# A change to a kernel

A Trainium2 kernel in raw Bass. Each change is traced through the code before it is run; then its result is given, and at the end why.

## The inputs

The reference program's inputs, by name, type and shape:

~~~text
dense_ctx: float32 [512, 16]
ids: int32 [512, 32]
tbl_0: float32 [1000, 16]
tbl_1: float32 [1250, 16]
tbl_2: float32 [1000, 16]
tbl_3: float32 [125000, 16]
tbl_4: float32 [1000, 16]
tbl_5: float32 [1000, 16]
tbl_6: float32 [125000, 16]
tbl_7: float32 [12500, 16]
tbl_8: float32 [1250, 16]
tbl_9: float32 [1000, 16]
tbl_10: float32 [12500, 16]
tbl_11: float32 [125000, 16]
tbl_12: float32 [1000, 16]
tbl_13: float32 [12500, 16]
tbl_14: float32 [12500, 16]
tbl_15: float32 [12500, 16]
tbl_16: float32 [12500, 16]
tbl_17: float32 [1250, 16]
tbl_18: float32 [1000, 16]
tbl_19: float32 [1250, 16]
tbl_20: float32 [1000, 16]
tbl_21: float32 [1250, 16]
tbl_22: float32 [125000, 16]
tbl_23: float32 [1000, 16]
tbl_24: float32 [1000, 16]
tbl_25: float32 [1000, 16]
tbl_26: float32 [1250, 16]
tbl_27: float32 [12500, 16]
tbl_28: float32 [12500, 16]
tbl_29: float32 [12500, 16]
tbl_30: float32 [1250, 16]
tbl_31: float32 [125000, 16]
W_top1: float32 [272, 512]
b_top1: float32 [512]
W_top2: float32 [512, 256]
b_top2: float32 [256]
W_top3: float32 [256, 1]
L0_rec_W0: float32 [128, 1024]
L0_rec_b0: float32 [128]
L0_rec_W1: float32 [128, 2048]
L0_rec_b1: float32 [128]
L0_rec_W2: float32 [128, 2048]
L0_rec_b2: float32 [128]
~~~

## The kernel

This version passes the check below. Parts that the changes do not touch are left out, as marked.

~~~python
from contextlib import ExitStack
from dataclasses import dataclass
import concourse.bass as bass
from concourse import mybir
P = 128
FIELDS, EMBED, BATCH = 32, 16, 512
HALF = 64
ROWS = 32
CHUNKS = BATCH // ROWS
N = ROWS * EMBED
GATHERS = FIELDS * ROWS // P
GROUP = 4
TILES = FIELDS * HALF // P
GROUPS = TILES // GROUP
ROT = FIELDS // 2
# ... lines 16 to 22 stand in the diff
I32 = mybir.dt.int32
U32 = mybir.dt.uint32
ALU = mybir.AluOpType
ACT = mybir.ActivationFunctionType
AX = mybir.AxisListType
assert N == 512 and TILES == 16 and GROUPS == 4
@dataclass(frozen=True)
class Pair:
    layer: int
# ... lines 32 to 35 left out
    by: str
    count: int
    split: int
@dataclass(frozen=True)
class Step:
    layer: int
    chunk: int
    k: int
    group: int
    pairs: tuple
    def by(self, *engines):
# ... lines 47 to 92 stand in the diff
        def psum(name):
            return ctx.enter_context(nc.psum_tensor(name, [P, N], F32))
        def sem(name):
            return ctx.enter_context(nc.semaphore(name))
        x_dram = nc.dram_tensor("x_scratch", (CHUNKS, 2 * FIELDS, N), F32, kind="Internal").ap()
        idx = sb("idx", [P, CHUNKS * GATHERS], I32)
        row0 = sb("row0", [P, CHUNKS * GATHERS], I32)
        rows_all = sb("rows_all", [P, CHUNKS * GATHERS], I32)
# ... lines 101 to 107 stand in the diff
        z = sb("z", [P, Z_SLOTS, GROUP, N])
        z_high = sb("z_high", [P, PAIR_SLOTS, 2, N], F32R)
        z_low = sb("z_low", [P, PAIR_SLOTS, 2, N], F32R)
        zl_full = sb("zl_full", [P, N])
        zl_high = sb("zl_high", [P, N], F32R)
        zl_parts = sb("zl_parts", [P, N], F32R)
        w_direct = sb("w_direct", [P, 2 * TILES, P])
        w_high = sb("w_high", [P, GROUP, P], F32R)
        w_low = sb("w_low", [P, GROUP, P], F32R)
        wl_high = sb("wl_high", [P, P], F32R)
        wl_parts = sb("wl_parts", [P, P], F32R)
        columns = sb("columns", [P, 11])
        bias, bt1, bt2, wt3 = columns[:, 0:3], columns[:, 3:7], columns[:, 7:9], columns[:, 9:11]
        kept01 = sb("kept01", [P, 2, N])
        kept2 = sb("kept2", [P, N])
        sum01 = sb("sum01", [P, BATCH])
        sum2 = sb("sum2", [P, BATCH])
        dense_rows = sb("dense_rows", [P, BATCH // P, COPIES, EMBED])
        dense_high = sb("dense_high", [COPIES * EMBED, BATCH], F32R)
        dense_parts = sb("dense_parts", [COPIES * EMBED, BATCH], F32R)
        result = sb("result", [P, BATCH // P])
        wt1_high = sb("wt1_high", [P, 2, N], F32R)
        wt1_low = sb("wt1_low", [P, 2, N], F32R)
        wd_high = sb("wd_high", [COPIES * EMBED, N], F32R)
        wd_parts = sb("wd_parts", [COPIES * EMBED, N], F32R)
        wt2_high = sb("wt2_high", [P, 2 * N], F32R)
# ... lines 134 to 139 stand in the diff
        wt2 = flat(x_pair[:, 0, 8:10, :])
        wd = x_pair[0:COPIES * EMBED, 0, 10, :]
        sum01_high, sum01_low = zl_high[:], zl_parts[:]
        sum2_high, sum2_low = z_high[:, 0, 0], z_low[:, 0, 0]
        hid1_high, hid1_low = [parts[:, 1:3].rearrange("p s i n -> p (s i) n") for parts in (z_high, z_low)]
        acc = [psum("acc0"), psum("acc1"), psum("acc2")]
        h1 = psum("h1")
        h2 = [psum("h2_even"), psum("h2_odd")]
        x_bank = psum("x_bank")
        spare = psum("spare")
# ... lines 150 to 155 stand in the diff
        rows_made = sem("rows_made")
        sym_made, w_rounded, w_ready = sem("sym_made"), sem("w_rounded"), sem("w_ready")
# ... lines 158 to 168 stand in the diff
        h_ready = [sem("h1_ready"), sem("h2_ready")]
        kept_out = [sem("kept0_out"), sem("kept1_out"), sem("kept2_out")]
        sum01_made, sum2_made = sem("sum01_made"), sem("sum2_made")
        top1_done, hid1_made, hid1_rounded, hid1_ready = (sem("top1_done"), sem("hid1_made"), sem("hid1_rounded"),
                                                          sem("hid1_ready"))
        top2_done, hid2_ready, top3_done = sem("top2_done"), sem("hid2_ready"), sem("top3_done")
        top_rounded, top_split, sum_rounded, sum_split = (sem("top_rounded"), sem("top_split"), sem("sum_rounded"),
                                                          sem("sum_split"))
        half_result, result_ready, out_stored = sem("half_result"), sem("result_ready"), sem("out_stored")
        def slot_of(pair):
            return pair.split % PAIR_SLOTS
        def products_of(pair):
# ... lines 181 to 245 stand in the diff
        @block.gpsimd
        def _(pool):
            def gather(c, j):
                rows = rows_all[:, c * GATHERS + j:c * GATHERS + j + 1]
                pool.indirect_dma_start(
                    gathered[:, c % X_SLOTS, j, :], None, table,
                    bass.IndirectOffsetOnAxis(ap=rows.bitcast(U32), axis=0),
                ).then_inc(gather_done[c % X_SLOTS], 16)
            pool.wait_ge(rows_made, 1)
# ... lines 255 to 273 stand in the diff
            nc.vector.tensor_tensor(rows_all[:], idx[:], row0[:], ALU.add).then_inc(rows_made, 1)
            dve.wait_ge(w0_here, 16)
            nc.vector.tensor_tensor(flat(w_sym), flat(w0[:, 0:GROUP]), flat(w0[:, GROUP:2 * GROUP]),
                                    ALU.add).then_inc(sym_made, 1)
            dve.wait_ge(w_rounded, 1)
            nc.vector.tensor_tensor(flat(w_low[:]), flat(w_sym), flat(w_high[:]).bitcast(F32),
                                    ALU.subtract).then_inc(w_ready, 1)
            dve.wait_ge(small_here, 16 * SMALL)
            dve.wait_ge(w_rounded, 2)
            nc.vector.scalar_tensor_tensor(out=wl_parts[:], in0=wl_high[:].bitcast(F32), scalar=signs[:, 1:2],
                                           in1=w0[:, 2 * GROUP], op0=ALU.mult, op1=ALU.add).then_inc(w_ready, 1)
            def free_slot(step):
                if step.group < Z_SLOTS:
                    return
                before = BY_GROUP[step.group - Z_SLOTS]
                for by, left in (("tensor", direct_used), ("pool", low_pool), ("vector", low_dve)):
                    pairs = before.by(by)
                    if pairs:
                        dve.wait_ge(left, pairs[-1].count + 1)
            def products0(step):
                dve.wait_ge(x0_here, X0_LOADS * 16 * step.chunk)
                nc.vector.tensor_tensor(z[:, step.group % Z_SLOTS], x_rep[:].unsqueeze(1).to_broadcast([P, GROUP, N]),
                                        x_rot[:], ALU.mult).then_inc(z_made, 1)
# ... lines 297 to 307 stand in the diff
                                            x_pair[:, chunk % 2, GROUP * k + first:GROUP * k + end, :],
                                            ALU.mult).then_inc(z_made if end == GROUP else first_made, 1)
            def low_part(pair):
                dve.wait_ge(high_made, pair.split + 1)
                nc.vector.tensor_tensor(z_low[:, slot_of(pair)], products_of(pair),
                                        z_high[:, slot_of(pair)].bitcast(F32), ALU.subtract).then_inc(low_dve, 1)
            def square_parts(chunk):
                dve.wait_ge(last_high, chunk + 1)
                nc.vector.scalar_tensor_tensor(out=zl_parts[:], in0=zl_high[:].bitcast(F32), scalar=signs[:, 0:1],
                                               in1=zl_full[:], op0=ALU.mult, op1=ALU.add).then_inc(last_parts, 1)
# ... lines 318 to 352 stand in the diff
            dve.wait_ge(top_rounded, 1)
            nc.vector.scalar_tensor_tensor(out=wd_parts[:], in0=wd_high[:].bitcast(F32),
                                           scalar=signs[0:COPIES * EMBED, 3:4],
                                           in1=wd, op0=ALU.mult, op1=ALU.add).then_inc(top_split, 1)
            split_top(top_rounded, 2, wt1, wt1_high[:], wt1_low[:], top_split)
            split_top(sum_rounded, 1, sum01[:], sum01_high, sum01_low, top_split)
            split_top(top_rounded, 3, wt2, wt2_high[:], wt2_low[:], top_split)
            sum_components(CHUNKS - 1, kept2[:], sum2, kept_out[2], sum2_made)
            split_top(sum_rounded, 2, sum2[:], sum2_high, sum2_low, sum_split)
            for m in range(4):
                split_top(hid1_rounded, m + 1, hid1[:, m, :], hid1_high[:, m, :], hid1_low[:, m, :], hid1_ready)
            dve.wait_ge(top3_done, 1)
            nc.vector.tensor_copy(result[:], out_bank[0][:, 0:BATCH // P]).then_inc(half_result, 1)
            dve.wait_ge(half_result, 1)
            nc.vector.tensor_tensor(result[:], out_bank[1][:, 0:BATCH // P], result[:],
# ... lines 368 to 373 stand in the diff
            for dst, src in smalls:
# ... lines 375 to 385 stand in the diff
                nc.scalar.activation(z_high[:, slot_of(pair)], products_of(pair), ACT.Copy).then_inc(high_made, 1)
            def squares(chunk):
                if chunk:
# ... lines 389 to 395 stand in the diff
            def relu(dst, layer, half=None):
                rows = slice(None) if half is None else slice(HALF * half, HALF * (half + 1))
# ... lines 398 to 404 stand in the diff
                if layer == 2:
                    if chunk:
                        act.wait_ge(sum2_made, chunk)
                    relu(kept2[:], 2).then_inc(kept_out[2], 1)
                    return
                if layer == 0:
                    if chunk:
                        wait_made(act, STEPS[1, chunk - 1, GROUPS - 1])
                    if chunk >= 2:
                        act.wait_ge(sum01_made, chunk - 1)
                elif chunk >= 2:
                    wait_made(act, STEPS[2, chunk - 2, GROUPS - 1])
                h = h1 if layer == 0 else h2[chunk % 2]
                relu(h[0:HALF, :], layer, 1)
                relu(h[HALF:P, :], layer, 1).then_inc(h_ready[layer], 1)
                relu(kept01[HALF * layer:HALF * (layer + 1), chunk % 2], layer, 0).then_inc(kept_out[layer], 1)
# ... lines 421 to 451 stand in the diff
            act.wait_ge(sum01_made, CHUNKS)
            nc.scalar.activation(sum01_high, sum01[:], ACT.Copy).then_inc(sum_rounded, 1)
            layer_out(2, CHUNKS - 1)
            act.wait_ge(sum2_made, CHUNKS)
            nc.scalar.activation(sum2_high, sum2[:], ACT.Copy).then_inc(sum_rounded, 1)
            for m in range(4):
                act.wait_ge(top1_done, m + 1)
                nc.scalar.activation(hid1[:, m, :], top_bank[m][:], ACT.Relu,
                                     bias=bt1[:, m:m + 1]).then_inc(hid1_made, 1)
                act.wait_ge(hid1_made, m + 1)
                nc.scalar.activation(hid1_high[:, m, :], hid1[:, m, :], ACT.Copy).then_inc(hid1_rounded, 1)
            for m in range(2):
                act.wait_ge(top2_done, m + 1)
# ... lines 465 to 476 stand in the diff
            def unsplit(pair, step):
# ... lines 478 to 484 stand in the diff
                first = TILES * (pair.layer - 1) + GROUP * pair.k + 2 * pair.i
                for i in range(2):
                    op = nc.tensor.matmul(acc[pair.layer][:], w_direct[:, first + i], products_of(pair)[:, i],
                                          start=i == 0 and pair is OPENS[pair.layer, pair.chunk],
                                          stop=i == 1 and pair is CLOSES[pair.layer, pair.chunk])
                op.then_inc(direct_used, 1)
            def split(pair):
                open_bank(pair)
                slot = slot_of(pair)
                pe.wait_ge(low_dve if pair.by == "vector" else low_pool, pair.count + 1)
                for part, (w, zs) in enumerate(((w_high, z_high), (w_low, z_high), (w_high, z_low))):
                    for i in range(2):
                        op = nc.tensor.matmul(acc[0][:], w[:, 2 * pair.i + i], zs[:, slot, i],
                                              start=part == i == 0 and pair is OPENS[pair.layer, pair.chunk],
                                              stop=part == 2 and i == 1 and pair is CLOSES[pair.layer, pair.chunk])
                    if pair.i == 1 and part == 0:
                        pe.wait_ge(last_parts, pair.chunk + 1)
                        nc.tensor.matmul(acc[0][:], wl_parts[:], zl_parts[:], start=False, stop=False)
                op.then_inc(pairs_used, 1)
            def three_products(bank, w, cols, x, start, stop):
# ... lines 505 to 533 stand in the diff
                cols = slice(m * P, (m + 1) * P)
                nc.tensor.matmul(top_bank[m][:], wd_parts[:, cols], dense_parts[:], start=True, stop=False)
                three_products(top_bank[m], (wt1_high[:, 0], wt1_low[:, 0]), cols, (sum01_high, sum01_low),
                               False, False)
            pe.wait_ge(sum_split, 1)
            for m in range(4):
                three_products(top_bank[m], (wt1_high[:, 1], wt1_low[:, 1]), slice(m * P, (m + 1) * P),
                               (sum2_high, sum2_low), False, True).then_inc(top1_done, 1)
            pe.wait_ge(top_split, 4)
            for k in range(4):
                pe.wait_ge(hid1_ready, k + 1)
                for m in range(2):
                    first = k * 2 * P + m * P
                    op = three_products(acc[m], (wt2_high, wt2_low), slice(first, first + P),
# ... lines 548 to 550 left out
            for k in range(2):
                pe.wait_ge(hid2_ready, k + 1)
                for m in range(4):
                    rows = hid2[:, k, :].rearrange("p (b m) -> p m b", m=4)[:, m, :]
                    op = nc.tensor.matmul(out_bank[k][:, m:m + 1], rows, wt3[:, k:k + 1], start=True, stop=True)
            op.then_inc(top3_done, 1)
def kernel(**inputs):
    import concourse.bacc as bacc
    import numpy as np
    from concourse.bass_utils import run_bass_kernel_spmd
# ... lines 561 to 567 stand in the diff
    signs[2 * EMBED:COPIES * EMBED, 2] = -1.0
    signs[1 * EMBED:2 * EMBED, 3] = -1.0
    arrays = {
# ... lines 571 to 576 stand in the diff
    }
    w0 = np.asarray(inputs["L0_rec_W0"]).reshape(P, FIELDS, FIELDS)
    f = np.arange(FIELDS)[:, None, None]
    other = (f + 1 + np.arange(ROT).reshape(1, GROUP, GROUP).transpose(0, 2, 1)) % FIELDS
    tall = w0[:, other, f].copy()
    tall[:, :, GROUP - 1, GROUP - 1] = 0.0
    square = np.zeros((P, FIELDS, GROUP, 1), np.float32)
    square[:, :, 0:3, 0] = w0[:, f[:, :, 0], f[:, :, 0]]
    arrays["W0"] = np.concatenate([w0[:, f, other], tall, square], axis=3).transpose(1, 2, 3, 0).reshape(P, -1)
    for i in (1, 2):
        w = np.asarray(inputs[f"L0_rec_W{i}"]).reshape(P, 2, TILES, HALF)
        arrays[f"W{i}"] = w.transpose(1, 3, 2, 0).reshape(P, -1)
    for name in ("W_top1", "W_top2"):
        arrays[name] = np.asarray(inputs[name])
    per_row = [inputs[name] for name in ("L0_rec_b0", "L0_rec_b1", "L0_rec_b2", "b_top1", "b_top2", "W_top3")]
    arrays["columns"] = np.concatenate([np.asarray(a).reshape(-1, P) for a in per_row], axis=0).T
    arrays = {f"in_{name}": np.ascontiguousarray(a) for name, a in arrays.items()}
    nc = bacc.Bacc("TRN2", target_bir_lowering=False, num_devices=1)
# ... lines 595 to 600 stand in the diff
~~~

## The check

Each version is built for the chip and then run in the instruction-level simulator with its race detector on. The run must end, and the outputs must be finite and agree with the reference within bounds. A version can fail by a data race, a semaphore race, a deadlock, NaN or inf, wrong values, a read of memory that it has not written, or a refusal by the build. The simulator fills memory that was never written with NaN and refuses most reads of bytes that still belong to an earlier tile.

## Change 1, to the kernel above

~~~diff
--- before.py
+++ after.py
@@ -16,7 +16,7 @@
 COPIES = 3
 Z_SLOTS, PAIR_SLOTS, X_SLOTS = 5, 3, 4
 X0_LOADS, SMALL, TOPS = GROUP + 1, 2, COPIES + 2
-BUSY = 12
+BUSY, BUSY_FROM = 24, 4
 AHEAD = 3
 F32 = mybir.dt.float32
 F32R = mybir.dt.float32r
@@ -47,46 +47,45 @@
         return [pair for pair in self.pairs if pair.by in engines]
 TURN = ((1, 0), (2, 0), (1, 1), (2, 1), (0, 0), (1, 2), (1, 3), (2, 2), (2, 3))
 OF = {0: 1, 1: 0, 2: -1}
-def hands(c, layer, k):
-    if layer == 0:
-        return ("vector", "vector") if c < 0 else ("pool", "pool")
-    return "tensor", "tensor"
+FIRST = ([(1, 0, k) for k in range(GROUPS)] + [(2, 0, 0), (0, 1, 0)] + [(2, 0, k) for k in range(1, GROUPS)]
+         + [(1, 1, 0), (1, 1, 1), (0, 2, 0), (1, 1, 2), (1, 1, 3)])
+def hands(layer, chunk):
+    return ("pool", "pool") if layer == 0 and chunk else ("tensor", "tensor")
 def plan():
     counts = {"group": 0, "tensor": 0, "vector": 0, "pool": 0, "split": 0}
-    def step(c, layer, chunk, k):
+    def step(layer, chunk, k):
         pairs = []
-        for i, by in enumerate(hands(c, layer, k)):
+        for i, by in enumerate(hands(layer, chunk)):
             pairs.append(Pair(layer, chunk, k, i, counts["group"], by, counts[by], counts["split"]))
             counts[by] += 1
             counts["split"] += by != "tensor"
         counts["group"] += 1
         return Step(layer, chunk, k, pairs[0].group, tuple(pairs))
-    start = step(-1, 0, 0, 0)
-    iterations = [[step(c, layer, c + OF[layer], k) for layer, k in TURN if 0 <= c + OF[layer] < CHUNKS]
-                  for c in range(CHUNKS + 1)]
-    return start, iterations
+    start = step(0, 0, 0)
+    order = FIRST + [(layer, c + OF[layer], k) for c in range(2, CHUNKS + 1) for layer, k in TURN
+                     if c + OF[layer] < CHUNKS]
+    return start, [step(*of) for of in order]
 START, PLAN = plan()
-STEPS = {(step.layer, step.chunk, step.k): step for steps in PLAN for step in steps} | {(0, 0, 0): START}
+STEPS = {(step.layer, step.chunk, step.k): step for step in PLAN} | {(0, 0, 0): START}
 BY_GROUP = {step.group: step for step in STEPS.values()}
+PLACE = {(step.layer, step.chunk, step.k): n for n, step in enumerate(PLAN)}
+RELU2, SUM01, SUM2 = 3, 1, 4
 def behind():
-    places = [(c, n) for c, steps in enumerate(PLAN) for n in range(len(steps))]
-    due = {place: [] for place in [*places, "left"]}
-    for at, (c, n) in enumerate(places):
-        for pair in PLAN[c][n].by("vector", "pool"):
-            after = at + (2 if pair.layer == 0 else 1)
-            due[places[after] if after < len(places) else "left"].append(pair)
+    due = {n: [] for n in range(len(PLAN) + 2)}
+    for n, step in enumerate(PLAN):
+        for pair in step.by("vector", "pool"):
+            due[n + (2 if pair.layer == 0 else 1)].append(pair)
     return due
 BEHIND = behind()
 ORDER = list(START.pairs)
-for c, steps in enumerate(PLAN):
-    for n, step in enumerate(steps):
-        ORDER += step.by("tensor") + BEHIND[c, n]
-ORDER += BEHIND["left"]
+for n, step in enumerate(PLAN):
+    ORDER += step.by("tensor") + BEHIND[n]
 OPENS = {(pair.layer, pair.chunk): pair for pair in reversed(ORDER)}
 CLOSES = {(pair.layer, pair.chunk): pair for pair in ORDER}
+assert not BEHIND[len(PLAN)] and not BEHIND[len(PLAN) + 1]
 def flat(tiles):
     return tiles.rearrange("p t o -> p (t o)")
-def dlrm_tower(nc, idx_in, row0_in, ident_in, signs_in, columns_in, table, dense, w0_in, w12_in, w_top1, w_top2, out):
+def dlrm_tower(nc, idx_in, row0_in, ident_in, sel_in, signs_in, columns_in, table, dense, w0_in, w12_in, w_top1, w_top2, out):
     with ExitStack() as ctx:
         def sb(name, shape, dt=F32):
             return ctx.enter_context(nc.sbuf_tensor(name, shape, dt))
@@ -101,7 +100,6 @@
         ident = sb("ident", [P, P])
         signs = sb("signs", [P, 4])
         gathered = sb("gathered", [P, X_SLOTS, GATHERS, EMBED])
-        x_t = sb("x_t", [P, 2, P])
         x_pair = sb("x_pair", [P, 2, TILES, N])
         x_rep = sb("x_rep", [P, N])
         x_rot = sb("x_rot", [P, GROUP, N])
@@ -134,6 +132,8 @@
         wt2_low = sb("wt2_low", [P, 2 * N], F32R)
         w0 = z[:, 2].rearrange("p t n -> p (t n)")[:, 0:(2 * GROUP + 1) * P].rearrange("p (t o) -> p t o", o=P)
         w_sym = z[:, 3].rearrange("p t n -> p (t n)")[:, 0:GROUP * P].rearrange("p (t o) -> p t o", o=P)
+        x_first = x_rot[0:FIELDS, 0, :]
+        sel = x_rot[0:FIELDS, 1:3].rearrange("p t n -> p (t n)")[:, 0:X0_LOADS * P].rearrange("p (t o) -> p t o", o=P)
         hid1 = x_pair[:, 0, 0:4, :]
         hid2 = x_pair[:, 0, 4:6, :]
         wt1 = x_pair[:, 0, 6:8, :]
@@ -150,6 +150,7 @@
         dense_bank = spare
         out_bank = [acc[2], h1]
         top_bank = [h1, h2[0], x_bank, spare]
+        rep_bank, rot_bank = x_bank, [acc[1], acc[2], h2[0], h2[1]]
         idx_here, w0_here = sem("idx_here"), sem("w0_here")
         w12_here = [sem("w1_here"), sem("w2_here")]
         ident_here, small_here, top_here = sem("ident_here"), sem("small_here"), sem("top_here")
@@ -158,11 +159,13 @@
         dense_rounded = sem("dense_rounded")
         dense_here, dense_turned, dense_ready = sem("dense_here"), sem("dense_turned"), sem("dense_ready")
         gather_done = [sem(f"gather_{s}") for s in range(X_SLOTS)]
-        x_turned, x_copied, x0_here = sem("x_turned"), sem("x_copied"), sem("x0_here")
+        first_here, sel_here, x0_here = sem("first_here"), sem("sel_here"), sem("x0_here")
+        spread, first_copied = sem("spread"), sem("first_copied")
         x_stored = [sem("x_stored_even"), sem("x_stored_odd")]
-        start_here = [sem(f"start_here_{j}") for j in range(GROUP + 1)]
+        first_pair_here = [sem(f"first_pair_here_{k}") for k in range(GROUPS)]
         xp_here = [[sem(f"xp_here_{b}_{k}") for k in range(GROUPS)] for b in range(2)]
-        start_made, z_made, first_made = sem("start_made"), sem("z_made"), sem("first_made")
+        start_made, start_done = sem("start_made"), sem("start_done")
+        z_made, first_made = sem("z_made"), sem("first_made")
         last_made, last_high, last_parts = sem("last_made"), sem("last_high"), sem("last_parts")
         high_made, low_dve, low_pool = sem("high_made"), sem("low_dve"), sem("low_pool")
         pairs_used, direct_used = sem("pairs_used"), sem("direct_used")
@@ -181,65 +184,61 @@
             return z[:, pair.group % Z_SLOTS, 2 * pair.i:2 * pair.i + 2]
         def wait_made(eng, step):
             eng.wait_ge(z_made, step.group)
+        def store_x(eng, c):
+            eng.wait_ge(gather_done[c % X_SLOTS], 16 * GATHERS * (c // X_SLOTS + 1))
+            for half in range(2):
+                rows = x_dram[c, half * FIELDS:(half + 1) * FIELDS, :]
+                eng.dma_start(rows.rearrange("f (q n) -> (f q) n", q=GROUP),
+                              gathered[:, c % X_SLOTS].rearrange("p j e -> p (j e)")).then_inc(x_stored[c % 2], 16)
+        def load_x0(eng, c):
+            eng.wait_ge(x_stored[c % 2], 32 * (c // 2 + 1))
+            x = x_dram[c]
+            eng.dma_start(x_rep[:], x[0:FIELDS].unsqueeze(1).to_broadcast([FIELDS, GROUP, N])).then_inc(x0_here, 16)
+            for j in range(GROUP):
+                rotated = bass.AP(x.tensor, x.offset + (1 + GROUP * j) * N, [[N, FIELDS], [N, GROUP], [1, N]])
+                eng.dma_start(x_rot[:, j, :], rotated).then_inc(x0_here, 16)
         block = ctx.enter_context(nc.Block())
         @block.sync
         def _(sp):
             sp.dma_start(idx[:], idx_in).then_inc(idx_here, 16)
             sp.dma_start(row0[:], row0_in).then_inc(idx_here, 16)
             sp.dma_start(flat(w0), w0_in).then_inc(w0_here, 16)
-            for layer in range(2):
-                sp.dma_start(flat(w_direct[:, layer * TILES:(layer + 1) * TILES]), w12_in[layer]).then_inc(
-                    w12_here[layer], 16)
-            def store_x(c):
-                sp.wait_ge(x_copied, c + 1)
-                for half in range(2):
-                    rows = x_dram[c, half * FIELDS:(half + 1) * FIELDS, :]
-                    sp.dma_start(rows.rearrange("(q j) (e b) -> (j e) q b", j=GATHERS, b=ROWS),
-                                 x_t[:, c % 2].rearrange("p (q b) -> p q b", b=ROWS)).then_inc(x_stored[c % 2], 16)
-            def load_x0(c):
-                sp.wait_ge(x_stored[c % 2], 32 * (c // 2 + 1))
-                x = x_dram[c]
-                here = start_here if c == 0 else [x0_here] * X0_LOADS
-                sp.dma_start(x_rep[:], x[0:FIELDS].unsqueeze(1).to_broadcast([FIELDS, GROUP, N])).then_inc(here[0], 16)
-                for j in range(GROUP):
-                    rotated = bass.AP(x.tensor, x.offset + (1 + GROUP * j) * N, [[N, FIELDS], [N, GROUP], [1, N]])
-                    sp.dma_start(x_rot[:, j, :], rotated).then_inc(here[1 + j], 16)
+            sp.dma_start(flat(w_direct[:, 0:TILES]), w12_in[0]).then_inc(w12_here[0], 16)
             def load_pair(c, k):
                 for a in range(2):
                     rows = x_dram[c, ROT * a + GROUP * k:ROT * a + GROUP * (k + 1), :]
                     sp.dma_start(x_pair[HALF * a:HALF * (a + 1), c % 2, GROUP * k:GROUP * (k + 1), :],
                                  rows.unsqueeze(0).to_broadcast([HALF, GROUP, N])).then_inc(xp_here[c % 2][k], 16)
-            store_x(0)
-            load_x0(0)
-            for k in range(2):
-                load_pair(0, k)
-            store_x(1)
-            sp.wait_ge(start_made, GROUP)
-            sp.wait_ge(last_made, 1)
-            load_x0(1)
-            for k in range(2, GROUPS):
-                load_pair(0, k)
+            sp.wait_ge(gather_done[0], 16 * GATHERS)
+            sp.dma_start(x_first, gathered[:, 0].rearrange("p j e -> p (j e)")).then_inc(first_here, 16)
+            store_x(sp, 0)
+            sp.wait_ge(x_stored[0], 32)
+            x = x_dram[0]
+            for t in range(TILES):
+                both = bass.AP(x.tensor, x.offset + t * N, [[ROT * N, 2], [0, HALF], [1, N]])
+                sp.dma_start(x_pair[:, 0, t, :], both).then_inc(first_pair_here[t // GROUP], 16)
+            sp.dma_start(flat(w_direct[:, TILES:2 * TILES]), w12_in[1]).then_inc(w12_here[1], 16)
+            sp.wait_ge(x_stored[1], 32)
             for k in range(GROUPS):
                 load_pair(1, k)
-            for c, steps in enumerate(PLAN):
-                if c + 2 < CHUNKS:
-                    store_x(c + 2)
-                for step in steps:
-                    if step.layer == 0 and c + 2 < CHUNKS:
-                        wait_made(sp, step)
-                        sp.wait_ge(last_made, c + 2)
-                        load_x0(c + 2)
-                    if step.layer == 2 and c + 1 < CHUNKS:
-                        wait_made(sp, step)
-                        load_pair(c + 1, step.k)
-                if c == CHUNKS - 1:
-                    wait_made(sp, steps[-1])
-                    tops = [(wd[EMBED * i:EMBED * (i + 1)], w_top1[2 * P:, :]) for i in range(COPIES)] + [
-                        (wt1, w_top1[0:2 * P, :].rearrange("(k p) n -> p k n", p=P)),
-                        (wt2.rearrange("p (k n) -> p k n", k=4), w_top2.rearrange("(k p) n -> p k n", p=P))]
-                    assert len(tops) == TOPS
-                    for dst, src in tops:
-                        sp.dma_start(dst, src).then_inc(top_here, 16)
+            for step in PLAN:
+                if step.layer == 1 and step.k == 0 and step.chunk + 2 < CHUNKS:
+                    store_x(sp, step.chunk + 2)
+                if step.layer == 0 and step.chunk + 1 < CHUNKS:
+                    wait_made(sp, step)
+                    sp.wait_ge(last_made, step.chunk + 1)
+                    load_x0(sp, step.chunk + 1)
+                if step.layer == 2 and step.chunk + 2 < CHUNKS:
+                    wait_made(sp, step)
+                    load_pair(step.chunk + 2, step.k)
+            wait_made(sp, STEPS[1, CHUNKS - 1, GROUPS - 1])
+            wait_made(sp, STEPS[2, CHUNKS - 2, GROUPS - 1])
+            tops = [(wd[EMBED * i:EMBED * (i + 1)], w_top1[2 * P:, :]) for i in range(COPIES)] + [
+                (wt1, w_top1[0:2 * P, :].rearrange("(k p) n -> p k n", p=P)),
+                (wt2.rearrange("p (k n) -> p k n", k=4), w_top2.rearrange("(k p) n -> p k n", p=P))]
+            assert len(tops) == TOPS
+            for dst, src in tops:
+                sp.dma_start(dst, src).then_inc(top_here, 16)
             sp.wait_ge(result_ready, 1)
             sp.dma_start(out.rearrange("(p m) o -> p (m o)", p=P), result[:]).then_inc(out_stored, 16)
             sp.wait_ge(out_stored, 16)
@@ -255,19 +254,21 @@
             for c in range(AHEAD):
                 for j in range(GATHERS):
                     gather(c, j)
-            for c, steps in enumerate(PLAN):
-                ahead = c + AHEAD
-                if X_SLOTS <= ahead < CHUNKS:
-                    pool.wait_ge(x_turned, ahead - X_SLOTS + 1)
-                for n, step in enumerate(steps):
-                    for pair in step.by("pool"):
-                        pool.wait_ge(high_made, pair.split + 1)
-                        nc.gpsimd.tensor_tensor(z_low[:, slot_of(pair)], products_of(pair),
-                                                z_high[:, slot_of(pair)].bitcast(F32),
-                                                ALU.subtract).then_inc(low_pool, 1)
-                    if n == 0 and ahead < CHUNKS:
-                        for j in range(GATHERS):
-                            gather(ahead, j)
+            for step in PLAN:
+                for pair in step.by("pool"):
+                    pool.wait_ge(high_made, pair.split + 1)
+                    nc.gpsimd.tensor_tensor(z_low[:, slot_of(pair)], products_of(pair),
+                                            z_high[:, slot_of(pair)].bitcast(F32),
+                                            ALU.subtract).then_inc(low_pool, 1)
+                ahead = step.chunk + AHEAD
+                if step.layer == 1 and step.k == 0 and ahead < CHUNKS:
+                    if ahead >= X_SLOTS:
+                        before = ahead - X_SLOTS
+                        pool.wait_ge(x_stored[before % 2], 32 * (before // 2 + 1))
+                        if before == 0:
+                            pool.wait_ge(first_here, 16)
+                    for j in range(GATHERS):
+                        gather(ahead, j)
         @block.vector
         def _(dve):
             dve.wait_ge(idx_here, 32)
@@ -297,11 +298,14 @@
             def products(step):
                 chunk, k = step.chunk, step.k
                 if step.layer == 1:
-                    dve.wait_ge(xp_here[chunk % 2][k], 32 * (chunk // 2 + 1))
+                    if chunk:
+                        dve.wait_ge(xp_here[chunk % 2][k], 32 * ((chunk + 1) // 2))
+                    else:
+                        dve.wait_ge(first_pair_here[k], 16 * GROUP)
                 if k == 0:
                     dve.wait_ge(h_ready[step.layer - 1], chunk + 1)
                 h = h1 if step.layer == 1 else h2[chunk % 2]
-                runs = ((0, 2), (2, 4)) if step is PLAN[0][0] else ((0, 4),)
+                runs = ((0, 2), (2, 4)) if step is PLAN[0] else ((0, 4),)
                 for first, end in runs:
                     nc.vector.tensor_tensor(z[:, step.group % Z_SLOTS, first:end],
                                             h[:].unsqueeze(1).to_broadcast([P, end - first, N]),
@@ -318,35 +322,30 @@
             def sum_components(chunk, kept, total, ready, made):
                 dve.wait_ge(ready, chunk + 1)
                 nc.vector.tensor_reduce(total[:, chunk * ROWS:(chunk + 1) * ROWS],
-                                        kept.rearrange("p (e b) -> p b e", b=ROWS), AX.X, ALU.add).then_inc(made, 1)
-            dve.wait_ge(start_here[0], 16)
+                                        kept.rearrange("p (b e) -> p b e", b=ROWS), AX.X, ALU.add).then_inc(made, 1)
+            dve.wait_ge(first_copied, 1)
             for j in range(GROUP):
-                dve.wait_ge(start_here[1 + j], 16)
-                nc.vector.tensor_tensor(z[:, 0, j], x_rep[:], x_rot[:, j, :], ALU.mult).then_inc(start_made, 1)
-            for pair in START.pairs:
-                low_part(pair)
+                dve.wait_ge(spread, j + 2)
+                nc.vector.tensor_tensor(z[:, 0, j], x_rep[:], rot_bank[j][:], ALU.mult).then_inc(start_made, 1)
             square_parts(0)
-            for c, steps in enumerate(PLAN):
-                for n, step in enumerate(steps):
-                    free_slot(step)
-                    (products if step.layer else products0)(step)
-                    for pair in BEHIND[c, n]:
-                        if pair.by == "vector":
-                            low_part(pair)
-                    if step.layer == 0:
-                        square_parts(step.chunk)
-                    if c >= 1 and n == 2:
-                        sum_components(c - 1, kept01[:, (c - 1) % 2], sum01, kept_out[1], sum01_made)
-                    if c >= 2 and n == 3:
-                        sum_components(c - 2, kept2[:], sum2, kept_out[2], sum2_made)
-                if c == 1:
+            for n, step in enumerate(PLAN):
+                free_slot(step)
+                (products if step.layer else products0)(step)
+                for pair in BEHIND[n]:
+                    if pair.by == "vector":
+                        low_part(pair)
+                if step.layer == 0:
+                    square_parts(step.chunk)
+                for chunk in range(CHUNKS):
+                    if n == PLACE[2, chunk, 0] + SUM01:
+                        sum_components(chunk, kept01[:, chunk % 2], sum01, kept_out[1], sum01_made)
+                    if n == PLACE[2, chunk, GROUPS - 1] + SUM2:
+                        sum_components(chunk, kept2[:], sum2, kept_out[2], sum2_made)
+                if step is STEPS[1, 3, 0]:
                     dve.wait_ge(dense_rounded, 1)
                     nc.vector.scalar_tensor_tensor(
                         out=dense_parts[:], in0=dense_high[:].bitcast(F32), scalar=signs[0:COPIES * EMBED, 2:3],
                         in1=dense_bank[0:COPIES * EMBED, :], op0=ALU.mult, op1=ALU.add).then_inc(dense_ready, 1)
-            for pair in BEHIND["left"]:
-                if pair.by == "vector":
-                    low_part(pair)
             def split_top(rounded, count, full, high, low, done):
                 dve.wait_ge(rounded, count)
                 nc.vector.tensor_tensor(low, full, high.bitcast(F32), ALU.subtract).then_inc(done, 1)
@@ -368,6 +367,7 @@
                                     ALU.add).then_inc(result_ready, 1)
         @block.scalar
         def _(act):
+            act.dma_start(sel, sel_in).then_inc(sel_here, 16)
             act.dma_start(ident[:], ident_in).then_inc(ident_here, 16)
             smalls = [(signs[:], signs_in), (columns[:], columns_in)]
             assert len(smalls) == SMALL
@@ -375,11 +375,6 @@
                 act.dma_start(dst, src).then_inc(small_here, 16)
             for i in range(COPIES):
                 act.dma_start(dense_rows[:, :, i, :], dense.rearrange("(t p) e -> p t e", p=P)).then_inc(dense_here, 16)
-            def copy_x(c):
-                act.wait_ge(x_turned, c + 1)
-                if c >= 2:
-                    act.wait_ge(x_stored[c % 2], 32 * (c // 2))
-                nc.scalar.activation(x_t[:, c % 2], x_bank[:, 0:P], ACT.Copy).then_inc(x_copied, 1)
             def high_part(pair):
                 if pair.split >= PAIR_SLOTS:
                     act.wait_ge(pairs_used, pair.split - PAIR_SLOTS + 1)
@@ -389,7 +384,7 @@
                     act.wait_ge(x0_here, X0_LOADS * 16 * chunk)
                     act.wait_ge(last_parts, chunk)
                 else:
-                    act.wait_ge(start_here[0], 16)
+                    act.wait_ge(first_copied, 1)
                 nc.scalar.activation(zl_full[:], x_rep[:], ACT.Square).then_inc(last_made, 1)
                 act.wait_ge(last_made, chunk + 1)
                 nc.scalar.activation(zl_high[:], zl_full[:], ACT.Copy).then_inc(last_high, 1)
@@ -398,7 +393,9 @@
                 return nc.scalar.activation(dst, acc[layer][rows, :], ACT.Relu, bias=bias[rows, layer:layer + 1])
             def layer_out(layer, chunk):
                 closes = CLOSES[layer, chunk]
-                if closes.by == "tensor":
+                if closes in START.pairs:
+                    act.wait_ge(start_done, 1)
+                elif closes.by == "tensor":
                     act.wait_ge(direct_used, closes.count + 1)
                 else:
                     act.wait_ge(pairs_used, closes.split + 1)
@@ -421,31 +418,28 @@
             act.wait_ge(sym_made, 1)
             nc.scalar.activation(flat(w_high[:]), flat(w_sym), ACT.Copy).then_inc(w_rounded, 1)
             nc.scalar.activation(wl_high[:], w0[:, 2 * GROUP], ACT.Copy).then_inc(w_rounded, 1)
-            copy_x(0)
             act.wait_ge(small_here, 16 * SMALL)
+            act.wait_ge(spread, 1)
+            nc.scalar.activation(x_rep[:], rep_bank[:], ACT.Copy).then_inc(first_copied, 1)
             squares(0)
-            for pair in START.pairs:
-                act.wait_ge(start_made, 2 * (pair.i + 1))
-                high_part(pair)
-            copy_x(1)
-            act.wait_ge(dense_turned, 1)
-            nc.scalar.activation(dense_high[:], dense_bank[0:COPIES * EMBED, :], ACT.Copy).then_inc(dense_rounded, 1)
-            layer_out(0, 0)
-            for c, steps in enumerate(PLAN):
-                for n, step in enumerate(steps):
-                    if c >= 1 and n == 1:
-                        layer_out(1, c - 1)
-                    if c >= 2 and n == 2:
-                        layer_out(2, c - 2)
-                    if step.layer == 0:
-                        squares(step.chunk)
-                        if c + 2 < CHUNKS:
-                            copy_x(c + 2)
-                    for pair in step.by("vector", "pool"):
-                        wait_made(act, step)
-                        high_part(pair)
-                    if n == len(steps) - 1 and c + 1 < CHUNKS:
-                        layer_out(0, c + 1)
+            for n, step in enumerate(PLAN):
+                if step.layer and step.k == 0:
+                    layer_out(step.layer - 1, step.chunk)
+                    if step is STEPS[1, 0, 0]:
+                        store_x(act, 1)
+                        load_x0(act, 1)
+                for chunk in range(CHUNKS):
+                    if n == PLACE[2, chunk, GROUPS - 1] + RELU2:
+                        layer_out(2, chunk)
+                if step.layer == 0:
+                    squares(step.chunk)
+                for pair in step.by("vector", "pool"):
+                    wait_made(act, step)
+                    high_part(pair)
+                if step is STEPS[1, 2, 0]:
+                    act.wait_ge(dense_turned, 1)
+                    nc.scalar.activation(dense_high[:], dense_bank[0:COPIES * EMBED, :],
+                                         ACT.Copy).then_inc(dense_rounded, 1)
             act.wait_ge(top_here, 16 * TOPS)
             for high, full in ((wd_high, wd), (wt1_high, wt1), (wt2_high, wt2)):
                 nc.scalar.activation(high[:], full, ACT.Copy).then_inc(top_rounded, 1)
@@ -465,12 +459,6 @@
                 nc.scalar.activation(hid2[:, m, :], acc[m][:], ACT.Relu, bias=bt2[:, m:m + 1]).then_inc(hid2_ready, 1)
         @block.tensor
         def _(pe):
-            def turn_x(c):
-                pe.wait_ge(gather_done[c % X_SLOTS], 16 * GATHERS * (c // X_SLOTS + 1))
-                if c:
-                    pe.wait_ge(x_copied, c)
-                nc.tensor.transpose(x_bank[:, 0:P], gathered[:, c % X_SLOTS].rearrange("p j e -> p (j e)"),
-                                    ident[:]).then_inc(x_turned, 1)
             def open_bank(pair):
                 if pair is OPENS[pair.layer, pair.chunk] and pair.chunk:
                     pe.wait_ge(kept_out[pair.layer], pair.chunk)
@@ -478,7 +466,7 @@
                 open_bank(pair)
                 if pair is OPENS[pair.layer, 0]:
                     pe.wait_ge(w12_here[pair.layer - 1], 16)
-                if step is PLAN[0][0] and pair.i == 0:
+                if step is PLAN[0] and pair.i == 0:
                     pe.wait_ge(first_made, 1)
                 else:
                     wait_made(pe, step)
@@ -505,29 +493,40 @@
                 for n, (i, j) in enumerate(((0, 0), (1, 0), (0, 1))):
                     op = nc.tensor.matmul(bank[:], w[i][:, cols], x[j], start=start and n == 0, stop=stop and n == 2)
                 return op
+            def spread_first():
+                pe.wait_ge(sel_here, 16)
+                pe.wait_ge(first_here, 16)
+                for j, bank in enumerate([rep_bank, *rot_bank]):
+                    nc.tensor.matmul(bank[:], sel[:, j], x_first, start=True, stop=True).then_inc(spread, 1)
+            def start():
+                for pair in START.pairs:
+                    for i in range(2):
+                        pe.wait_ge(start_made, 2 * pair.i + i + 1)
+                        op = nc.tensor.matmul(acc[0][:], w_sym[:, 2 * pair.i + i], products_of(pair)[:, i],
+                                              start=pair.i == i == 0, stop=False)
+                    op.then_inc(direct_used, 1)
+                pe.wait_ge(w_ready, 2)
+                pe.wait_ge(last_parts, 1)
+                nc.tensor.matmul(acc[0][:], wl_parts[:], zl_parts[:], start=False, stop=True).then_inc(start_done, 1)
+            def turn_dense():
+                pe.wait_ge(dense_here, 16 * COPIES)
+                for i in range(BATCH // P):
+                    op = nc.tensor.transpose(dense_bank[0:COPIES * EMBED, i * P:(i + 1) * P],
+                                             dense_rows[:, i].rearrange("p c e -> p (c e)"), ident[:])
+                op.then_inc(dense_turned, 1)
             pe.wait_ge(ident_here, 16)
-            turn_x(0)
-            pe.wait_ge(w_ready, 2)
+            pe.wait_ge(gather_done[0], 16 * BUSY_FROM)
             for _ in range(BUSY):
-                nc.tensor.transpose(acc[2][:, 0:P], ident[:], ident[:])
-            for pair in START.pairs:
-                split(pair)
-            turn_x(1)
-            pe.wait_ge(dense_here, 16 * COPIES)
-            for i in range(BATCH // P):
-                op = nc.tensor.transpose(dense_bank[0:COPIES * EMBED, i * P:(i + 1) * P],
-                                         dense_rows[:, i].rearrange("p c e -> p (c e)"), ident[:])
-            op.then_inc(dense_turned, 1)
-            for c, steps in enumerate(PLAN):
-                for n, step in enumerate(steps):
-                    for pair in step.by("tensor"):
-                        unsplit(pair, step)
-                    for pair in BEHIND[c, n]:
-                        split(pair)
-                    if n == 2 and c + 2 < CHUNKS:
-                        turn_x(c + 2)
-            for pair in BEHIND["left"]:
-                split(pair)
+                nc.tensor.transpose(acc[0][:, 0:P], ident[:], ident[:])
+            spread_first()
+            start()
+            for n, step in enumerate(PLAN):
+                for pair in step.by("tensor"):
+                    unsplit(pair, step)
+                for pair in BEHIND[n]:
+                    split(pair)
+                if step is STEPS[1, 1, 0]:
+                    turn_dense()
             pe.wait_ge(dense_ready, 1)
             pe.wait_ge(top_split, 3)
             for m in range(4):
@@ -561,7 +560,10 @@
     tables = [np.asarray(inputs[f"tbl_{f}"]) for f in range(FIELDS)]
     first = np.concatenate([[0], np.cumsum([t.shape[0] for t in tables])[:-1]]).astype(np.int32)
     lay = lambda a: np.ascontiguousarray(
-        a.reshape(CHUNKS, ROWS, P // ROWS, GATHERS).transpose(2, 1, 0, 3).reshape(P, CHUNKS * GATHERS))
+        a.reshape(CHUNKS, GROUP, GATHERS, FIELDS).transpose(3, 1, 0, 2).reshape(P, CHUNKS * GATHERS))
+    near = 1 + GROUP * np.arange(GROUP)[:, None, None] + np.arange(FIELDS)[:, None] + np.arange(GROUP)
+    takes = np.concatenate([np.arange(FIELDS).repeat(GROUP).reshape(1, P), near.reshape(GROUP, P) % FIELDS])
+    sel = (np.arange(FIELDS)[:, None, None] == takes).astype(np.float32)
     signs = np.zeros((P, 4), np.float32)
     signs[1::GROUP, 0] = -1.0
     signs[2::GROUP, 1] = -1.0
@@ -571,6 +573,7 @@
         "idx": lay(np.asarray(inputs["ids"])),
         "row0": lay(np.broadcast_to(first, (BATCH, FIELDS))),
         "ident": np.eye(P, dtype=np.float32),
+        "sel": sel,
         "signs": signs,
         "table": np.concatenate(tables, axis=0),
         "dense_ctx": np.asarray(inputs["dense_ctx"]),
@@ -595,6 +598,6 @@
     ap = {name[3:]: nc.dram_tensor(name, a.shape, mybir.dt.from_np(a.dtype), kind="ExternalInput").ap()
           for name, a in arrays.items()}
     out = nc.dram_tensor("out", (BATCH, 1), F32, kind="ExternalOutput").ap()
-    dlrm_tower(nc, ap["idx"], ap["row0"], ap["ident"], ap["signs"], ap["columns"], ap["table"], ap["dense_ctx"],
+    dlrm_tower(nc, ap["idx"], ap["row0"], ap["ident"], ap["sel"], ap["signs"], ap["columns"], ap["table"], ap["dense_ctx"],
                ap["W0"], [ap["W1"], ap["W2"]], ap["W_top1"], ap["W_top2"], out)
     return run_bass_kernel_spmd(nc, [arrays], core_ids=[0]).results[0]["out"]
~~~

### Trace

1. The diff, in order:
   - Constants: `BUSY` goes from 12 to 24, and `BUSY_FROM = 4` is new.
   - Plan: a flat `PLAN` with a hand-written `FIRST`. The `START` pairs go to "tensor". `PLACE`, `RELU2`, `SUM01` and `SUM2` are new.
   - Buffers: `x_t` goes. `x_first` and `sel` are views of `x_rot`.
   - Banks: `rep_bank` is `x_bank`, and `rot_bank` is acc1, acc2, h2_even, h2_odd.
   - Semaphores: `first_here`, `sel_here`, `spread`, `first_copied`, `first_pair_here`, `start_done`.
   - sync: gathered rows are stored directly, chunk 0 pairs load per t, and `load_pair` runs two chunks ahead.
   - gpsimd: slot reuse waits on `x_stored`.
   - vector: start products read PSUM, and reductions use `(b e)`.
   - scalar: loads `sel`, copies `x_rep`, and issues `store_x(act, 1)` and `load_x0(act, 1)`.
   - tensor: filler transposes after a `gather_done[0]` wait, then `spread_first`, `start`, `turn_dense`.
   - Host: new `lay`, and `sel`.

2. Layout. GATHERS = 32*32/128 = 8, so `gathered[:, s]` is [128, 128] fp32. The new `lay` reshapes to (16, 4, 8, 32) and transposes to (field, q, chunk, j). Partition 4f+q, column j, therefore holds batch 8q+j. Flattened, field f has n = (8q+j)*16+e = 16b+e. `x_first` is [32, 512], 16384 elements like the source, and flat order agrees. `"p (b e) -> p b e"` matches.

3. `sel`: `takes` has row 0 = p//4 and rows 1..4 = (1+4j+f+i)%32, shape [5, 128]; `sel` is [32, 5, 128]. The view takes 640 of the 1024 elements in `x_rot[0:32, 1:3]`, disjoint from `x_first` in slot 0. The matmul has K=32, M=128, N=512 fp32, one bank. The rows equal the AP in `load_x0`, whose largest row is 1+12+31+3 = 47 < 64. Legal.

4. Can `x_rot` or `x_rep` be overwritten while still read? `load_x0(act, 1)` follows `layer_out(0, 0)`, which waits `start_done` 1. The tensor queue increments that after `spread_first`, after `start_made` 4 and after `last_parts` 1. The matmul, product and square readers are all finished. Closed.

5. PSUM reuse. acc1 is read by the j=0 product. The first (1,0,0) matmul follows the tensor wait for `start_made` 4. h2_even is next written in `layer_out(1, 0)`, behind `start_done`. x_bank is read by one ACT copy after `spread` 1. The acc0 fillers are followed by `start=pair.i == i == 0`, which clears the bits. Closed.

6. `w_sym` lies in z slot 3 and is now read by the tensor engine in `start`. Group 3 is (1,0,2). (1,0,0) earlier waits `h_ready[0]` 1, hence `start_done`, so slot 3 is free. Group 5 reuses slot 0 after `direct_used` 2, and `start` makes two such increments. Closed.

7. Pair counts. Chunk 0 waits 16*4 = 64 on `first_pair_here[k]`, fed by four loads. Chunks 1 and 2 wait 32 on different parity semaphores, and chunk 3 waits 64. These agree with one load per parity turn. `x0_here` is 80 for chunk 1 and 160 for chunk 2; load 2 is issued only after `wait_made` for (0,1,0), so the waits stay distinct.

8. Filler wait: `pe.wait_ge(gather_done[0], 16 * BUSY_FROM)` waits for 64. The pool issues eight gathers in a row for chunk 0, each `.then_inc(gather_done[c % X_SLOTS], 16)`, total 128, with nothing between them. Which increments make 64? The Trainium skill's DMA page says each of the 16 engines posts its own +1, and that with two DMAs in flight on one semaphore a later one's early completions can fill the count. Any mix of the eight can meet 64. The fillers read only `ident`, covered by `ident_here`, so no value depends on it. The wait itself is still met by different increments. The full waits for 128 on sync are unambiguous, and chunk 4 adds to this semaphore only much later. The other new multi-DMA waits (`first_pair_here` 64, `x_stored` 32) are totals. This is the only intermediate one, and it is a semaphore race.

9. x_dram order on sync. At (1,0,0) sync runs `store_x(sp, 2)`: two DMAs into x_dram[2], with `x_stored[0]` going to 64. FIRST next gives (1,0,1..3), then (2,0,0), then (0,1,0). At (2,0,0), `step.chunk + 2` is 2, so sync waits `z_made` 5 and issues `load_pair(2, 0)`, which reads x_dram[2, 0:4] and [16:20]. `load_pair` has no `x_stored` wait. The wait for 64 sits in `load_x0(sp, 2)`, one step later at (0,1,0).

10. Does `z_made` 5 imply the store landed? The vector queue reached it through `first_pair_here`, `h_ready` and `direct_used`, none fed by store 2. The pool's first wait on `x_stored[0]` is only for 32, at (1,1,0). Both DMAs sit on the sync queue, but the DMA page says one queue does not order a read after an earlier write; only the completion semaphore does. A DRAM read-after-write is unordered.

11. Middle trip, c=5: store 7 at (1,5,0), `load_x0(7)` at (0,6,0) in the same turn, `load_pair(7, 0)` at (2,5,0) in turn 6. The wait for the store precedes it. For chunk 3, (0,2,0) in FIRST precedes (2,1,0). Only chunk 2's k=0 load is exposed.

12. Gather slots: chunk 4 waits `x_stored[0]` 32 and `first_here`; chunk 5 waits `x_stored[1]` 32. Store 3 is issued after sync has seen `x_stored[1]` at 32, so counts do not mix. Closed.

13. Weighing. Two faults remain. The partial `gather_done[0]` wait at 64 out of 128 is met first, before any matmul of the tower, and is ambiguous on every schedule. The unordered store and load of x_dram[2] comes later, near group 5. Neither gives a cycle of waits, and values would probably be right. The forecast is a semaphore race at the filler wait, with the DRAM data race as the next most likely report.

Verdict before the run: it fails with a semaphore race (chance of passing: 10 in 100).

### Result

The version failed with a semaphore race.

~~~text
SemaphoreRace: PE (I-1856) waits for semaphore $115 gather_0 >= 64, which can be met by Pool (I-425) (incremented it to 16), Pool (I-428) (incremented it to 32), Pool (I-431) (incremented it to 48), Pool (I-434) (incremented it to 64) and also by Pool (I-437) (incremented it to 80), Pool (I-440) (incremented it to 96), Pool (I-443) (incremented it to 112), Pool (I-446) (incremented it to 128): on hardware the wait may pass after either.
~~~

## Trying a fix

Step 8 found this: I-1856 is the filler wait on `gather_0`, and Pool's I-425 to I-446 are its eight gathers. Only 128 fixes which increments count, so `BUSY_FROM` must be `GATHERS`. Steps 9 and 10 found the unordered `load_pair(2, 0)`; it needs the `x_stored` wait.

~~~diff
--- before.py
+++ after.py
@@ -17,5 +17,5 @@
 Z_SLOTS, PAIR_SLOTS, X_SLOTS = 5, 3, 4
 X0_LOADS, SMALL, TOPS = GROUP + 1, 2, COPIES + 2
-BUSY, BUSY_FROM = 24, 4
+BUSY, BUSY_FROM = 24, GATHERS
 AHEAD = 3
 F32 = mybir.dt.float32
@@ -206,4 +206,5 @@
             sp.dma_start(flat(w_direct[:, 0:TILES]), w12_in[0]).then_inc(w12_here[0], 16)
             def load_pair(c, k):
+                sp.wait_ge(x_stored[c % 2], 32 * (c // 2 + 1))
                 for a in range(2):
                     rows = x_dram[c, ROT * a + GROUP * k:ROT * a + GROUP * (k + 1), :]
~~~

The filler wait now needs all eight increments. Chunk 4 adds to `gather_0` only after `x_stored[0]` reaches 32, hence after those eight. Each `load_pair` now follows its chunk's completed store; sync issues the next store of that parity later, so its count is unambiguous. Store 2 needs only gathers issued up front, so no cycle of waits appears. The remaining risk is a fault hidden behind the first, since the run stopped there. Chance of passing: 83 in 100.

The patched version passed the check.

The pass confirms that the full count clears the semaphore race. The `load_pair` hunk was not tried alone, so the run does not prove that it was needed; the patched version was not run on a chip.

The patch cures the fault. It gives up the fillers' start at half of the gathers and their overlap with the last four. A separate semaphore for the first four could keep it, with the full waits recounted.

## Why change 1 failed

The message gives the rule: increments of which any mix may meet a wait make it ambiguous. Where a wait counts DMA increments, an uncounted increment is safe only when ordered after the wait, or after the increments that the wait counted; here the last four gathers are ordered after neither.

The original kernel waited on this semaphore only for full batches, in `turn_x`, and reused a gather slot only after `x_turned`.

On a chip this wait alone harms nothing, by the code. The fillers read `ident`, guarded by `ident_here`, and write acc0, which `start=pair.i == i == 0` later overwrites. The real reader of the gathered rows, the load of `x_first`, waits for the full `16 * GATHERS`. Only the start time of the fillers varies.

The trace in hindsight. The forecast was right, by the right cause. Step 8 decided it, and the result confirms it.

The failing run does not test steps 9 and 10, since it stopped at the first fault. The store of `x_dram[2]` against `load_pair(2, 0)` holds from the code and the DMA page: not run as a failure. The patched version lacks it, because `load_pair` now waits for 64 on `x_stored[0]` for chunk 2.

To carry over. When a change adds a wait on a semaphore that several unordered DMAs increment, check that each increment which the wait does not count is ordered after the wait or after the increments that it counts. Where some increment is ordered after neither, the count is ambiguous, even if the wait only sets the timing of filler work.
